# Mamba selective-scan block, layer norm, gated feed-forward, second layer norm

A Trainium2 kernel in raw Bass, and a series of changes to it. Each change is traced through the code, then its result is given.

The kernel works through rows of two 512-token chunks. In each chunk the vector engine runs 64 scans (`STEPS`), paced by `Exp` decays that the scalar engine writes into the `decay` PSUM banks and by `drive` products from gpsimd. The tensor engine transposes the scanned states through `tp`, sums them into `yb`, and between those steps runs the products listed in `DENSE`, which rotate through the `ring` PSUM banks. The tables `PE_SIDE`, `ACT_SIDE` and `DVE_SIDE` place this side work at (quad, step) positions of each engine's program, so the head of the next chunk and the output and feed-forward tail of the previous chunk overlap the scans. Everything across engines is ordered by counting semaphores: `room` waits for the evacuation of the item that last used a `ring` bank, and `decay_before` names the scan that must finish before a `decay` bank is rewritten.

## The inputs

The reference program's inputs, by name, type and shape:

~~~text
L0_attn_x: float32 [8, 1024, 256]
L0_attn_W_in: float32 [1024, 256]
L0_attn_conv_w: float32 [512, 4]
L0_attn_conv_b: float32 [512]
L0_attn_W_xproj: float32 [48, 512]
L0_attn_W_dt: float32 [512, 16]
L0_attn_b_dt: float32 [512]
L0_attn_A_log: float32 [512, 16]
L0_attn_D_skip: float32 [512]
L0_attn_W_out: float32 [256, 512]
L0_ffn_w_gate: int32 [768, 256]
L0_ffn_w_up: int32 [768, 256]
L0_ffn_w_down: int32 [256, 768]
~~~

## The kernel

This version passes the check below.

~~~python
from contextlib import ExitStack
import concourse.bass as bass
from concourse import mybir
P = 128
T = 512
TB = T // P
TS = 32
DECAYS = 2
DM = 256
DI = 512
CB = DI // P
N = 16
R = 16
KW = 4
HD = 768
HB = HD // P
DH = DM // P
EPS = 1e-5
QUADS = CB * N // 4
STEPS = CB * N
EXP_LN_SET = "natural_log_exp_and_others"
ALU = mybir.AluOpType
ACT = mybir.ActivationFunctionType
F32 = mybir.dt.float32
I32 = mybir.dt.int32
PE_SIDE = {
    (0, 1): [("xi", 0)], (0, 3): [("xi", 1)], (1, 1): [("xi", 2)], (1, 3): [("xi", 3), ("turn", 3)],
    (2, 1): [("z", 0)], (2, 2): [("z", 1), ("out", 0)], (3, 1): [("z", 2)], (4, 1): [("z", 3)],
    (4, 3): [("out", 1), ("out", 2)], (5, 0): [("out", 3), ("xproj", 0)], (5, 3): [("x1T", 0)],
    (6, 0): [("dt", 0), ("dt", 1)], (6, 1): [("x1T", 1), ("dt", 2), ("dt", 3)], (6, 3): [("turn", 0)],
    (7, 1): [("gate", 0)], (7, 2): [("up", 0)], (8, 1): [("gate", 1)], (8, 3): [("up", 1)],
    (9, 1): [("gate", 2)], (9, 3): [("up", 2)], (10, 0): [("turn", 1)], (10, 1): [("up", 3)],
    (10, 2): [("gate", 3)], (11, 2): [("gate", 4)], (11, 3): [("up", 4)], (12, 1): [("gate", 5)],
    (12, 2): [("up", 5)], (13, 2): [("down", 0)], (13, 3): [("turn", 2), ("down", 1)],
    (14, 3): [("down", 2)], (15, 1): [("down", 3)],
}
ACT_SIDE = {
    (0, 1): [("xi", 0)], (0, 3): [("xi", 1)], (1, 0): [("y", 3)], (1, 1): [("xi", 2)],
    (2, 0): [("xi", 3)], (2, 1): [("z", 0)], (2, 2): [("z", 1)], (4, 0): [("z", 2)], (4, 1): [("z", 3)],
    (5, 0): [("y", 0)], (5, 2): [("xproj", 0)], (6, 0): [("x1T", 0)], (6, 1): [("x1T", 1)],
    (7, 2): [("tanh", 0)], (8, 2): [("tanh", 1)], (9, 0): [("y", 1)], (9, 3): [("tanh", 2)],
    (10, 2): [("tanh", 3)], (11, 2): [("tanh", 4)], (12, 2): [("tanh", 5)],
    (13, 0): [("y", 2), ("log", 0)], (14, 2): [("log", 1)],
}
SILU_QUAD = 4
SILU_ORDER = [
    ("side", 0), ("decay", 0), ("hT", 0), ("decay", 1), ("hT", 1), ("decay", 2), ("side", 1),
    ("decay", 3), ("side", 2), ("side", 3), ("u", 0), ("u", 1), ("hT", 2), ("u", 2), ("u", 3), ("hT", 3),
    ("sz", 0), ("hT", 4), ("sz", 1), ("sz", 2), ("sz", 3), ("decay", 4), ("side", 4), ("hT", 5),
    ("decay", 5), ("side", 5), ("hT", 6), ("side", 6), ("decay", 6), ("hT", 7), ("side", 7), ("decay", 7),
]
DVE_SIDE = {
    (0, 0): [("dt_half", 1)], (0, 2): [("conv", 0, 0)], (0, 3): [("conv", 0, 1)],
    (1, 0): [("conv", 1, 0)], (1, 2): [("conv", 1, 1)],
    (1, 3): [("conv", 2, 0), ("norm2", 0), ("conv", 2, 1)], (2, 0): [("skip", 3), ("conv", 3, 0)],
    (2, 1): [("conv", 3, 1)], (2, 3): [("r1", 0)], (4, 3): [("r1", 1), ("r1", 2)], (5, 0): [("r1", 3)],
    (5, 1): [("norm1", 0)], (6, 1): [("xb", 0), ("xb", 1)], (6, 3): [("xb", 2)], (7, 0): [("xb", 3)],
    (7, 1): [("skip", 0), ("min", 0)], (7, 3): [("gs", 0)], (8, 1): [("hid", 0)], (8, 3): [("gs", 1)],
    (9, 1): [("hid", 1)], (9, 3): [("gs", 2), ("hid", 2)], (10, 1): [("skip", 1)], (10, 3): [("gs", 3)],
    (11, 3): [("gs", 4)], (12, 0): [("hid", 3), ("hid", 4)], (12, 2): [("gs", 5)], (13, 0): [("hid", 5)],
    (13, 2): [("dt_half", 0)], (13, 3): [("r2", 0), ("min", 1)], (14, 0): [("skip", 2)],
    (14, 2): [("r2", 1)], (15, 3): [("r2", 2), ("r2", 3)],
}
RING = 3
DENSE = [
    ("xi", 0), ("xi", 1), ("xi", 2), ("xi", 3), ("turn", 3), ("z", 0), ("z", 1), ("out", 0), ("z", 2),
    ("z", 3), ("out", 1), ("out", 2), ("out", 3), ("xproj", 0), ("x1T", 0), ("dt", 0), ("dt", 1),
    ("x1T", 1), ("dt", 2), ("dt", 3), ("turn", 0), ("gate", 0), ("up", 0), ("gate", 1), ("up", 1),
    ("gate", 2), ("up", 2), ("turn", 1), ("up", 3), ("gate", 3), ("gate", 4), ("up", 4), ("gate", 5),
    ("up", 5), ("down", 0), ("turn", 2), ("down", 1), ("down", 2), ("down", 3),
]
HEAD = ("xi", "xproj", "dt")
TAIL = ("out", "x1T", "gate", "up", "down")
POOL_GATE = {2: 3, 8: 0, 11: 1, 15: 2}
POOL_NORM = {0: 1, 6: 0}
class Chunk:
    def __init__(self, row, half):
        self.row, self.half = row, half
    def __add__(self, d):
        return Chunk(self.row, self.half + d)
    @property
    def parity(self):
        return self.half % 2
    def count(self, per, i):
        return self.row * (2 * per) + (self.half * per + i)
    def tokens(self):
        return self.row * (2 * T) + self.half * T
def wait(eng, sem, value):
    if not isinstance(value, int) or value > 0:
        eng.wait_ge(sem, value)
def decay_slot(parity, i):
    return (i + parity * (STEPS % DECAYS)) % DECAYS
def decay_before(parity, i):
    if i >= DECAYS:
        return i - DECAYS
    slot = decay_slot(parity, i)
    return max(j for j in range(STEPS) if decay_slot(1 - parity, j) == slot) - STEPS
def ring_slot(what, i):
    return DENSE.index((what, i)) % RING
def in_chunk(item, kind):
    what, i = item
    if what in TAIL or item == ("turn", CB - 1):
        return kind != "first"
    return kind != "end" and (what not in HEAD or kind != "last")
def one_round_back(what, i, kind, kind_of_previous):
    at, chunks = DENSE.index((what, i)) - RING, 0
    while True:
        if at < 0:
            at, chunks, kind = at + len(DENSE), chunks - 1, kind_of_previous
        if chunks < -1 or kind is None:
            return None
        if in_chunk(DENSE[at], kind):
            return DENSE[at], chunks
        at -= RING
def mamba_ffn(nc, x, xT, W_inT, conv_w, conv_b, W_xT, W_dtT, b_dt, A_log, D_skip, W_outT,
              w_gT, w_uT, w_dT, out):
    ROWS = x.shape[0] // (2 * T)
    bc_dram = nc.dram_tensor("bc_scratch", [2 * N, T], F32, kind="Internal").ap()
    with ExitStack() as ctx:
        def sb(name, shape, dt=F32):
            return ctx.enter_context(nc.sbuf_tensor(name, shape, dt))
        def pb(name):
            return ctx.enter_context(nc.psum_tensor(name, [P, 512], F32))
        def sem(name):
            return ctx.enter_context(nc.semaphore(name))
        w_in = sb("w_in", [P, DH, 2 * DI])
        w_x = sb("w_x", [P, CB, R + 2 * N])
        w_dt = sb("w_dt", [R, DI])
        w_out = sb("w_out", [P, CB, DM])
        w_g = sb("w_g", [P, DH, HD])
        w_u = sb("w_u", [P, DH, HD])
        w_d = sb("w_d", [P, HB, DM])
        cw = sb("cw", [P, CB, KW])
        cbias = sb("cbias", [P, CB])
        bdt = sb("bdt", [P, CB])
        dsk = sb("dsk", [P, CB])
        a_neg = sb("a_neg", [P, CB, N])
        ident = sb("ident", [P, P])
        of_token = sb("of_token", [P, TS])
        half_neg = sb("half_neg", [P, TB])
        eps = sb("eps", [P, TB])
        spare = sb("spare", [P, 1])
        xt = sb("xt", [P, 2, DH, T])
        res = sb("res", [P, TB, DM])
        xi = sb("xi", [P, 2, KW - 1 + T])
        hist = sb("hist", [P, CB, KW - 1])
        acc = sb("acc", [P, CB, T])
        u = sb("u", [P, 2, CB, T])
        dt = sb("dt", [P, CB, T])
        dtu = sb("dtu", [P, CB, T])
        sz = sb("sz", [P, CB, T])
        b_all = sb("b_all", [P, N, T])
        c_col = sb("c_col", [P, 4, N])
        diag_c = sb("diag_c", [P, 4, N, TS])
        dbl = sb("dbl", [R + 2 * N, T])
        drive = sb("drive", [P, 4, 2, T])
        h = sb("h", [P, 2, T, 4])
        state = sb("state", [P, STEPS])
        hT = sb("hT", [P, 2, T])
        yt = sb("yt", [P, T])
        yg = sb("yg", [P, CB, T])
        hid = sb("hid", [P, HB, T])
        stats = sb("stats", [P, 2, TB, 6])
        mv = sb("mv", [P, 2, TB, 2])
        var = sb("var", [P, 2, TB])
        rstd = sb("rstd", [P, 2, TB])
        tp = [pb(f"tp{i}") for i in range(2)]
        yb = pb("yb")
        ring = [pb(f"ring{i}") for i in range(RING)]
        decay = [pb(f"decay{i}") for i in range(DECAYS)]
        def bank(what, i):
            return ring[ring_slot(what, i)]
        l_in = sem("l_in"); l_cv = sem("l_cv"); l_w = sem("l_w"); l_xt = [sem("l_xt0"), sem("l_xt1")]; l_res = sem("l_res")
        st_bc = sem("st_bc"); l_c = sem("l_c"); l_b = [sem(f"l_b{g}") for g in range(4)]
        st_out = sem("st_out")
        p_t = sem("p_t"); p_y = sem("p_y"); p_xi = sem("p_xi"); p_z = sem("p_z"); p_x = sem("p_x")
        p_dt = sem("p_dt"); p_turn = sem("p_turn"); p_out = sem("p_out"); p_x1T = sem("p_x1T")
        p_gate = sem("p_gate"); p_up = sem("p_up"); p_down = sem("p_down")
        a_da = sem("a_da"); a_ev = sem("a_ev"); a_xi = sem("a_xi"); a_u = sem("a_u"); a_z = sem("a_z")
        a_sz = sem("a_sz"); a_dbl = sem("a_dbl"); a_e = sem("a_e"); a_ln = sem("a_ln")
        a_y = sem("a_y"); a_x1T = sem("a_x1T"); a_th = sem("a_th"); a_set = sem("a_set")
        v_h = sem("v_h"); v_st = sem("v_st"); v_y = sem("v_y"); v_conv = sem("v_conv")
        v_xb = sem("v_xb"); v_mn = sem("v_mn"); v_dt = sem("v_dt"); v_dtu = sem("v_dtu")
        v_r1 = sem("v_r1"); v_s1 = sem("v_s1"); v_x1 = sem("v_x1"); v_gs = sem("v_gs")
        v_hid = sem("v_hid"); v_r2 = sem("v_r2"); v_s2 = sem("v_s2"); v_o = sem("v_o")
        v_set = sem("v_set")
        g_set = sem("g_set"); g_dr = sem("g_dr"); g_dc = sem("g_dc"); g_y = sem("g_y")
        g_n = [sem("g_n1"), sem("g_n2")]
        conv_loads = [
            (cw[:, :, :], conv_w.rearrange("(a p) n -> p a n", p=P)),
            (cbias[:, :], conv_b),
        ]
        loads = [
            (w_x[:, :, :], W_xT.rearrange("(a p) n -> p a n", p=P)),
            (w_dt[:, :], W_dtT),
            (bdt[:, :], b_dt),
            (a_neg[:, :, :], A_log.rearrange("(a p) n -> p a n", p=P)),
            (dsk[:, :], D_skip),
            (w_out[:, :, :], W_outT.rearrange("(a p) n -> p a n", p=P)),
            (w_g[:, :, :].bitcast(I32), w_gT.rearrange("(a p) n -> p a n", p=P)),
            (w_u[:, :, :].bitcast(I32), w_uT.rearrange("(a p) n -> p a n", p=P)),
            (w_d[:, :, :].bitcast(I32), w_dT.rearrange("(a p) n -> p a n", p=P)),
        ]
        ALL_LOADED = 16 * (1 + len(loads))
        SETUP_V = 4
        block = ctx.enter_context(nc.Block())
        @block.sync
        def _(eng):
            def load_xt(k):
                eng.dma_start(xt[:, k.parity, :, :],
                              xT[:, bass.ds(k.tokens(), T)].rearrange("(a p) t -> p a t", p=P))\
                   .then_inc(l_xt[k.parity], 16)
            def spread_bc(k, b_first=False):
                wait(eng, a_dbl, k.count(2, 2))
                eng.dma_start(bc_dram, dbl[R:R + 2 * N, :]).then_inc(st_bc, 16)
                wait(eng, st_bc, k.count(16, 16))
                if b_first:
                    for g in range(4):
                        load_b(g)
                for n in range(N):
                    g, s = n // 4, n % 4
                    eng.dma_start(c_col[s:P - 3 + s:4, g, :], bc_dram[N + n, :].rearrange("(b t) -> t b", t=TS),
                                  allow_slow_non_contiguous=True).then_inc(l_c, 16)
            def load_b(g):
                src = bc_dram[4 * g:4 * g + 4, :].rearrange("(o n) t -> o n t", o=1)
                eng.dma_start(b_all[:, 4 * g:4 * g + 4, :], src.to_broadcast([P, 4, T]))\
                   .then_inc(l_b[g], 16)
            def store(k):
                wait(eng, v_o, k.count(4, 4))
                eng.dma_start(out[bass.ds(k.tokens(), T), :].rearrange("(a p) d -> p a d", p=P),
                              res[:, :, :]).then_inc(st_out, 16)
            def load_res(k):
                wait(eng, st_out, k.count(16, 0))
                eng.dma_start(res[:, :, :],
                              x[bass.ds(k.tokens(), T), :].rearrange("(a p) d -> p a d", p=P))\
                   .then_inc(l_res, 16)
            def chunk(k, tail, head, more, late=True):
                if late:
                    store(k + -2)
                if tail:
                    load_res(k + -1)
                if head:
                    spread_bc(k + 1)
                if more:
                    if tail:
                        wait(eng, p_up, k.count(6, 0))
                    else:
                        wait(eng, p_z, k.count(4, 4))
                    load_xt(k + 2)
                if head:
                    for g in range(4):
                        wait(eng, g_dr, k.count(32, 24 + 2 * g + 2))
                        load_b(g)
            load_xt(Chunk(0, 0))
            for half in (slice(0, DI), slice(DI, 2 * DI)):
                eng.dma_start(w_in[:, :, half], W_inT[:, half].rearrange("(a p) n -> p a n", p=P))\
                   .then_inc(l_in if half.start == 0 else l_w, 16)
                if half.start == 0:
                    for dst, src in conv_loads:
                        eng.dma_start(dst, src).then_inc(l_cv, 16)
            for dst, src in loads:
                eng.dma_start(dst, src).then_inc(l_w, 16)
            load_xt(Chunk(0, 1))
            spread_bc(Chunk(0, 0), b_first=True)
            for half in range(2):
                chunk(Chunk(0, half), half == 1, True, True, False)
            with eng.Fori(1, ROWS - 1) as row:
                for half in range(2):
                    chunk(Chunk(row, half), True, True, True)
            for half in range(2):
                chunk(Chunk(ROWS - 1, half), True, half == 0, False)
            kl = Chunk(ROWS - 1, 1)
            store(kl + -1)
            load_res(kl)
            store(kl)
            eng.wait_ge(st_out, 2 * ROWS * 16)
        @block.gpsimd
        def _(eng):
            def drive_unit(k, j):
                cb, n = j // 8, 2 * (j % 8)
                wait(eng, v_h, k.count(STEPS, 2 * (j - 4) + 2))
                if cb == 0 and n % 4 == 0:
                    wait(eng, l_b[n // 4], k.count(16, 16))
                if j % 16 == 0:
                    wait(eng, v_dtu, k.count(2, j // 16 + 1))
                src = dtu[:, cb, :].rearrange("p (o t) -> p o t", o=1).to_broadcast([P, 2, T])
                nc.gpsimd.tensor_tensor(drive[:, j % 4, :, :], src, b_all[:, n:n + 2, :],
                                        ALU.mult).then_inc(g_dr, 1)
            def diagonals(k, g):
                if g == 0:
                    wait(eng, l_c, k.count(16 * N, 16 * N))
                wait(eng, p_y, k.count(64, -64 + 4 * (12 + g) + 4))
                mask = of_token[:, :].rearrange("p (o t) -> p o t", o=1).to_broadcast([P, N, TS])
                col = c_col[:, g, :].rearrange("p (b o) -> p b o", o=1).to_broadcast([P, N, TS])
                nc.gpsimd.tensor_tensor(diag_c[:, g, :, :], mask, col, ALU.mult).then_inc(g_dc, 1)
            def gate_y(k, cb):
                wait(eng, v_y, k.count(4, cb + 1))
                wait(eng, a_sz, k.count(4, cb + 1))
                nc.gpsimd.tensor_tensor(yg[:, cb, :], yg[:, cb, :], sz[:, cb, :], ALU.mult).then_inc(g_y, 1)
            def inverse_std(k, norm):
                wait(eng, (v_s1, v_s2)[norm], k.count(8, 8))
                nc.gpsimd.tensor_tensor(var[:, norm, :], mv[:, norm, :, 1], eps[:, :], ALU.add)\
                  .then_inc(g_n[norm], 1)
                eng.wait_ge(g_n[norm], k.count(2, 1))
                nc.gpsimd.tensor_tensor(rstd[:, norm, :], var[:, norm, :], half_neg[:, :], ALU.pow)\
                  .then_inc(g_n[norm], 1)
            def chunk(k, tail, head, late=True, first=False):
                for q in range(QUADS):
                    drive_unit(k, 2 * q)
                    drive_unit(k, 2 * q + 1)
                    if q == 1 and first:
                        for g in range(3):
                            diagonals(k, g)
                    if q in POOL_GATE:
                        cb = POOL_GATE[q]
                        if cb < CB - 1:
                            gate_y(k, cb)
                        elif not first:
                            gate_y(k + -1, cb)
                    if POOL_NORM.get(q) == 1 and late:
                        inverse_std(k + -2, 1)
                    if POOL_NORM.get(q) == 0 and tail:
                        inverse_std(k + -1, 0)
                    if q in ((2,) if first else (0, 1)):
                        diagonals(k, 3 if first else q + 2)
                    if q in (14, 15) and head:
                        diagonals(k + 1, q - 14)
            nc.gpsimd.memset(ident[:, :], 0.0).then_inc(g_set, 1)
            nc.gpsimd.memset(half_neg[:, :], -0.5).then_inc(g_set, 1)
            nc.gpsimd.memset(eps[:, :], EPS).then_inc(g_set, 1)
            nc.gpsimd.memset(of_token[:, :], 1.0).then_inc(g_set, 1)
            eng.wait_ge(g_set, 4)
            nc.gpsimd.affine_select(out=ident[:, :], in_=ident[:, :], compare_op=ALU.not_equal, fill=1.0,
                                    base=0, pattern=[[-1, P]], channel_multiplier=1).then_inc(g_set, 1)
            eng.wait_ge(g_set, 5)
            for base, sign in ((0, 1), (3, -1)):
                nc.gpsimd.affine_select(out=of_token[:, :], in_=of_token[:, :], compare_op=ALU.is_ge,
                                        fill=0.0, base=base, pattern=[[-4 * sign, TS]],
                                        channel_multiplier=sign).then_inc(g_set, 1)
                eng.wait_ge(g_set, 6 if sign > 0 else 7)
            for half in range(2):
                chunk(Chunk(0, half), half == 1, True, False, half == 0)
            with eng.Fori(1, ROWS - 1) as row:
                for half in range(2):
                    chunk(Chunk(row, half), True, True)
            for half in range(2):
                chunk(Chunk(ROWS - 1, half), True, half == 0)
            inverse_std(Chunk(ROWS - 1, 0), 1)
            gate_y(Chunk(ROWS - 1, 1), CB - 1)
            inverse_std(Chunk(ROWS - 1, 1), 0)
            inverse_std(Chunk(ROWS - 1, 1), 1)
        @block.scalar
        def _(eng):
            act = nc.scalar.activation
            def decay_step(k, i):
                cb, n = i // N, i % N
                wait(eng, v_h, k.count(STEPS, decay_before(k.parity, i) + 1))
                if i % 32 == 0:
                    wait(eng, v_dt, k.count(2, i // 32 + 1))
                act(decay[decay_slot(k.parity, i)][:, :], dt[:, cb, :], ACT.Exp,
                    scale=a_neg[:, cb, n:n + 1]).then_inc(a_da, 1)
            def evacuate(k, g):
                wait(eng, p_t, k.count(64, g + 1))
                wait(eng, p_y, k.count(64, g - 1))
                act(hT[:, g % 2, :], tp[g % 2][:, :], ACT.Copy).then_inc(a_ev, 1)
            def copy_xi(k, cb):
                wait(eng, p_xi, k.count(4, cb + 1))
                if cb >= 2:
                    wait(eng, v_conv, k.count(20, 5 * (cb - 1)))
                else:
                    wait(eng, v_dtu, k.count(2, 0))
                wait(eng, a_u, k.count(4, 0))
                act(acc[:, cb, :], bank("xi", cb)[:, :], ACT.Identity, scale=cw[:, cb, KW - 1:KW],
                    bias=cbias[:, cb:cb + 1]).then_inc(a_xi, 1)
                act(xi[:, cb % 2, KW - 1:], bank("xi", cb)[:, :], ACT.Copy).then_inc(a_xi, 1)
            def copy_z(k, cb):
                wait(eng, p_z, k.count(4, cb + 1))
                wait(eng, g_y, k.count(4, cb - 3))
                act(sz[:, cb, :], bank("z", cb)[:, :], ACT.Copy).then_inc(a_z, 1)
            def copy_y(k, cb):
                wait(eng, p_y, k.count(64, 16 * (cb + 1)))
                wait(eng, p_turn, k.count(4, cb))
                act(yt[:, :], yb[:, :], ACT.Copy).then_inc(a_y, 1)
            def silu_u(k, cb):
                wait(eng, v_conv, k.count(20, 5 * (cb + 1)))
                wait(eng, v_y, k.count(4, -4))
                act(u[:, k.parity, cb, :], acc[:, cb, :], ACT.Silu).then_inc(a_u, 1)
            def silu_z(k, cb):
                eng.wait_ge(a_z, k.count(4, cb + 1))
                act(sz[:, cb, :], sz[:, cb, :], ACT.Silu).then_inc(a_sz, 1)
            def copy_dbl(k):
                wait(eng, p_x, k.count(1, 1))
                wait(eng, st_bc, k.count(16, 0))
                for b in range(2):
                    act(dbl[:, b * T // 2:(b + 1) * T // 2], bank("xproj", 0)[b * P // 2:b * P // 2 + R + 2 * N, 0:T // 2],
                        ACT.Copy).then_inc(a_dbl, 1)
            def softplus_log(k, half):
                tmp = xi[:, :, 0:T]
                wait(eng, v_mn, k.count(2, half + 1))
                act(tmp, tmp, ACT.Exp).then_inc(a_e, 1)
                eng.wait_ge(a_e, k.count(2, half + 1))
                act(tmp, tmp, ACT.Ln, bias=1.0).then_inc(a_ln, 1)
            def copy_x1T(k, dh):
                wait(eng, p_x1T, k.count(2, dh + 1))
                act(xt[:, (k.parity + 1) % 2, dh, :], bank("x1T", dh)[:, :], ACT.Copy).then_inc(a_x1T, 1)
            def tanh_gate(k, m):
                wait(eng, p_gate, k.count(6, m + 1))
                act(hid[:, m, :], bank("gate", m)[:, :], ACT.Tanh, scale=0.5).then_inc(a_th, 1)
            def side(k, q, j, tail, head, first):
                for what, i in ACT_SIDE.get((q, j), []):
                    if what == "xi" and head:
                        copy_xi(k + 1, i)
                    if what == "z":
                        copy_z(k, i)
                    if what == "xproj" and head:
                        copy_dbl(k + 1)
                    if what == "log" and head:
                        if i == 0:
                            nc.scalar.preload_act_table_set(EXP_LN_SET)
                        softplus_log(k + 1, i)
                    if what == "y":
                        if i < CB - 1:
                            copy_y(k, i)
                        elif not first:
                            copy_y(k + -1, i)
                    if what == "x1T" and tail:
                        copy_x1T(k + -1, i)
                    if what == "tanh" and tail:
                        tanh_gate(k + -1, i)
            def decays(k, q, j, head):
                i = 4 * q + 2 + j
                if i < STEPS:
                    decay_step(k, i)
                elif head:
                    decay_step(k + 1, i - STEPS)
            def evacuations(k, q, j, first):
                if q >= 1:
                    evacuate(k, 4 * (q - 1) + j)
                elif not first:
                    evacuate(k + -1, 60 + j)
            def silu_quads(k, q, tail, head):
                for step in SILU_ORDER:
                    what, i = step
                    if what == "decay":
                        decays(k, q + i // 4, i % 4, head)
                    if what == "hT":
                        evacuations(k, q + i // 4, i % 4, False)
                    if what == "side":
                        side(k, q + i // 4, i % 4, tail, head, False)
                    if what == "u" and head:
                        silu_u(k + 1, i)
                    if what == "sz":
                        silu_z(k, i)
            def chunk(k, tail, head, first=False):
                q = 0
                while q < QUADS:
                    if q == SILU_QUAD:
                        silu_quads(k, q, tail, head)
                        q += 2
                        continue
                    for j in range(4):
                        decays(k, q, j, head)
                        evacuations(k, q, j, first)
                        side(k, q, j, tail, head, first)
                    q += 1
            k0 = Chunk(0, 0)
            eng.wait_ge(l_cv, 16 * len(conv_loads))
            for cb in range(CB):
                copy_xi(k0, cb)
            for cb in range(CB):
                silu_u(k0, cb)
            copy_dbl(k0)
            nc.scalar.preload_act_table_set(EXP_LN_SET)
            eng.wait_ge(l_w, ALL_LOADED)
            act(a_neg[:, :, :], a_neg[:, :, :], ACT.Exp).then_inc(a_set, 1)
            softplus_log(k0, 0)
            eng.wait_ge(v_set, SETUP_V)
            decay_step(k0, 0)
            decay_step(k0, 1)
            softplus_log(k0, 1)
            for half in range(2):
                chunk(Chunk(0, half), half == 1, True, half == 0)
            with eng.Fori(1, ROWS - 1) as row:
                for half in range(2):
                    chunk(Chunk(row, half), True, True)
            for half in range(2):
                chunk(Chunk(ROWS - 1, half), True, half == 0)
            kl = Chunk(ROWS - 1, 1)
            for g in range(60, 64):
                evacuate(kl, g)
            copy_y(kl, CB - 1)
            for dh in range(DH):
                copy_x1T(kl, dh)
            for m in range(HB):
                tanh_gate(kl, m)
        @block.vector
        def _(eng):
            tt, ts, stt = nc.vector.tensor_tensor, nc.vector.tensor_scalar, nc.vector.scalar_tensor_tensor
            def scan(k, i):
                q = i // 4
                wait(eng, a_da, k.count(STEPS, i + 1))
                if i % 2 == 0:
                    wait(eng, g_dr, k.count(32, i // 2 + 1))
                if i % 4 == 0:
                    wait(eng, p_t, k.count(64, 4 * (q - 1)))
                start = 0.0
                if k.parity:
                    start = state[:, i:i + 1]
                    if i == 0:
                        eng.wait_ge(v_st, k.count(QUADS // 2, QUADS // 2))
                elif i % 4 == 0 and q >= 2:
                    eng.wait_ge(v_st, k.count(QUADS // 2, q - 1))
                nc.vector.tensor_tensor_scan(h[:, q % 2, :, i % 4], decay[decay_slot(k.parity, i)][:, :],
                                             drive[:, (i // 2) % 4, i % 2, :], start, ALU.mult, ALU.add)\
                  .then_inc(v_h, 1)
            def save_state(k, q):
                eng.wait_ge(v_h, k.count(STEPS, 4 * q + 4))
                nc.vector.tensor_copy(state[:, 4 * q:4 * q + 4], h[:, q % 2, T - 1, :]).then_inc(v_st, 1)
            def add_skip(k, cb):
                wait(eng, p_turn, k.count(4, cb + 1))
                if cb == 0:
                    wait(eng, p_out, k.count(4, 0))
                    wait(eng, a_u, k.count(4, 4))
                stt(yg[:, cb, :], u[:, k.parity, cb, :], dsk[:, cb:cb + 1], bank("turn", cb)[:, :], ALU.mult, ALU.add)\
                    .then_inc(v_y, 1)
            def conv(k, cb, part):
                s = cb % 2
                done = 5 * cb
                if part == 0:
                    wait(eng, v_conv, k.count(20, done))
                    wait(eng, v_dtu, k.count(2, 0))
                    if k.parity:
                        nc.vector.tensor_copy(xi[:, s, 0:KW - 1], hist[:, cb, :]).then_inc(v_conv, 1)
                    else:
                        nc.vector.memset(xi[:, s, 0:KW - 1], 0.0).then_inc(v_conv, 1)
                    wait(eng, a_xi, k.count(8, 2 * cb + 2))
                    eng.wait_ge(v_conv, k.count(20, done + 1))
                    nc.vector.tensor_copy(hist[:, cb, :], xi[:, s, T:T + KW - 1])\
                      .then_inc(v_conv, 1)
                for tap in ((2,), (1, 0))[part]:
                    eng.wait_ge(v_conv, k.count(20, done + 4 - tap))
                    stt(acc[:, cb, :], xi[:, s, tap:tap + T], cw[:, cb, tap:tap + 1], acc[:, cb, :],
                        ALU.mult, ALU.add).then_inc(v_conv, 1)
            def add_bias(k, cb):
                wait(eng, p_dt, k.count(4, cb + 1))
                if cb == 0:
                    wait(eng, a_u, k.count(4, 4))
                ts(acc[:, cb, :], bank("dt", cb)[:, :], bdt[:, cb:cb + 1], None, ALU.add).then_inc(v_xb, 1)
            def clamp(k, half):
                eng.wait_ge(v_xb, k.count(4, 2 * half + 2))
                if half == 1:
                    eng.wait_ge(v_dt, k.count(2, 1))
                else:
                    eng.wait_ge(v_conv, k.count(20, 20))
                ts(xi[:, :, 0:T], acc[:, 2 * half:2 * half + 2, :], 40.0, None, ALU.min).then_inc(v_mn, 1)
            def dt_half(k, half):
                two = slice(2 * half, 2 * half + 2)
                wait(eng, a_ln, k.count(2, half + 1))
                wait(eng, a_da, k.count(STEPS, -STEPS + 32 * (half + 1)))
                tt(dt[:, two, :], acc[:, two, :], xi[:, :, 0:T], ALU.max).then_inc(v_dt, 1)
                eng.wait_ge(v_dt, k.count(2, half + 1))
                wait(eng, a_u, k.count(4, 4))
                wait(eng, g_dr, k.count(32, -32 + 16 * (half + 1)))
                tt(dtu[:, two, :], dt[:, two, :], u[:, k.parity, two, :], ALU.mult).then_inc(v_dtu, 1)
            def add_and_stats(k, tb, norm, ready, what, done, stat):
                wait(eng, ready, k.count(4, tb + 1))
                if norm == 0 and tb == 0:
                    wait(eng, l_res, k.count(16, 16))
                tt(res[:, tb, :], bank(what, tb)[:, 0:DM], res[:, tb, :], ALU.add).then_inc(done, 1)
                eng.wait_ge(done, k.count(4, tb + 1))
                nc.vector.bn_stats(stats[:, norm, tb, :], res[:, tb, :]).then_inc(stat, 1)
                eng.wait_ge(stat, k.count(8, 2 * tb + 1))
                nc.vector.memset(spare[:, :], 0.0)
                nc.vector.bn_aggr(mv[:, norm, tb, :], stats[:, norm, tb, :]).then_inc(stat, 1)
            def normalise(k, norm, done):
                wait(eng, g_n[norm], k.count(2, 2))
                for tb in range(TB):
                    ts(res[:, tb, :], res[:, tb, :], mv[:, norm, tb, 0:1], rstd[:, norm, tb:tb + 1],
                       ALU.subtract, ALU.mult).then_inc(done, 1)
            def gate_silu(k, m):
                wait(eng, a_th, k.count(6, m + 1))
                stt(hid[:, m, :], hid[:, m, :], 1.0, bank("gate", m)[:, :], ALU.add, ALU.mult).then_inc(v_gs, 1)
            def hidden(k, m):
                wait(eng, p_up, k.count(6, m + 1))
                eng.wait_ge(v_gs, k.count(6, m + 1))
                tt(hid[:, m, :], bank("up", m)[:, :], hid[:, m, :], ALU.mult).then_inc(v_hid, 1)
            def side(k, q, j, tail, head, first, late):
                for what, i, *part in DVE_SIDE.get((q, j), []):
                    if what == "dt_half":
                        if i == 1:
                            dt_half(k, 1)
                        elif head:
                            dt_half(k + 1, 0)
                    if what == "conv" and head:
                        conv(k + 1, i, part[0])
                    if what == "skip":
                        if i < CB - 1:
                            add_skip(k, i)
                        elif not first:
                            add_skip(k + -1, i)
                    if what == "xb" and head:
                        add_bias(k + 1, i)
                    if what == "min" and head:
                        clamp(k + 1, i)
                    if what == "r1" and tail:
                        add_and_stats(k + -1, i, 0, p_out, "out", v_r1, v_s1)
                    if what == "norm1" and tail:
                        normalise(k + -1, 0, v_x1)
                    if what == "gs" and tail:
                        gate_silu(k + -1, i)
                    if what == "hid" and tail:
                        hidden(k + -1, i)
                    if what == "r2" and tail:
                        add_and_stats(k + -1, i, 1, p_down, "down", v_r2, v_s2)
                    if what == "norm2" and late:
                        normalise(k + -2, 1, v_o)
            def chunk(k, tail, head, first=False, late=True):
                for q in range(QUADS):
                    for j in range(4):
                        scan(k, 4 * q + j)
                        side(k, q, j, tail, head, first, late)
                    if not k.parity:
                        save_state(k, q)
            k0 = Chunk(0, 0)
            eng.wait_ge(l_cv, 16 * len(conv_loads))
            for cb in range(CB):
                conv(k0, cb, 0)
                conv(k0, cb, 1)
            eng.wait_ge(l_w, ALL_LOADED)
            for w, s in ((w_g, 1.0 / 127.0), (w_u, 1.0 / 127.0)):
                ts(w[:, :, :], w[:, :, :].bitcast(I32), s, None, ALU.mult).then_inc(v_set, 1)
            ts(w_d[:, :, :], w_d[:, :, :].bitcast(I32), 1.0 / 127.0, 0.5, ALU.mult, ALU.mult)\
                .then_inc(v_set, 1)
            eng.wait_ge(a_set, 1)
            ts(a_neg[:, :, :], a_neg[:, :, :], -1.0, None, ALU.mult).then_inc(v_set, 1)
            for cb in range(CB):
                add_bias(k0, cb)
            clamp(k0, 0)
            dt_half(k0, 0)
            clamp(k0, 1)
            for half in range(2):
                chunk(Chunk(0, half), half == 1, True, half == 0, False)
            with eng.Fori(1, ROWS - 1) as row:
                for half in range(2):
                    chunk(Chunk(row, half), True, True)
            for half in range(2):
                chunk(Chunk(ROWS - 1, half), True, half == 0)
            kl = Chunk(ROWS - 1, 1)
            normalise(kl + -1, 1, v_o)
            add_skip(kl, CB - 1)
            for tb in range(TB):
                add_and_stats(kl, tb, 0, p_out, "out", v_r1, v_s1)
            normalise(kl, 0, v_x1)
            for m in range(HB):
                gate_silu(kl, m)
                hidden(kl, m)
            for tb in range(TB):
                add_and_stats(kl, tb, 1, p_down, "down", v_r2, v_s2)
            normalise(kl, 1, v_o)
        @block.tensor
        def _(eng):
            mm = nc.tensor.matmul
            def transposes(k, g):
                q, f = g // 4, g % 4
                if f == 0:
                    wait(eng, v_h, k.count(STEPS, 4 * q + 4))
                wait(eng, a_ev, k.count(64, g - 1))
                for b in range(4):
                    t0 = (4 * f + b) * TS
                    last = nc.tensor.transpose(tp[g % 2][:, b * P:(b + 1) * P],
                                               h[:, q % 2, t0:t0 + TS, :].rearrange("p t s -> p (t s)"), ident[:, :])
                last.then_inc(p_t, 1)
            def sum_states(k, g):
                q, f = g // 4, g % 4
                if g % 16 == 0:
                    wait(eng, a_y, k.count(4, g // 16))
                if g < 16 and f == 0:
                    wait(eng, g_dc, k.count(4, q + 1))
                wait(eng, a_ev, k.count(64, g + 1))
                for b in range(4):
                    last = mm(yb[b * TS:(b + 1) * TS, f * P:(f + 1) * P], diag_c[:, q % 4, 4 * f + b, :],
                              hT[:, g % 2, b * P:(b + 1) * P], start=g % 16 == 0, stop=q % 4 == 3,
                              skip_group_check=True)
                last.then_inc(p_y, 1)
            def product(bank, pairs, done):
                for i, (lhsT, rhs) in enumerate(pairs):
                    last = mm(bank, lhsT, rhs, start=i == 0, stop=i == len(pairs) - 1)
                last.then_inc(done, 1)
            def room(k, what, i, kind, kind_of_previous):
                found = one_round_back(what, i, kind, kind_of_previous)
                if found is None:
                    return
                (w, n), chunks = found
                k = k + chunks
                evacuated = {
                    "xi": (a_xi, (k + 1).count(8, 2 * n + 2)),
                    "z": (a_z, k.count(4, n + 1)),
                    "xproj": (a_dbl, (k + 1).count(2, 2)),
                    "dt": (v_xb, (k + 1).count(4, n + 1)),
                    "turn": (v_y, (k if n < CB - 1 else k + -1).count(4, n + 1)),
                    "out": (v_r1, (k + -1).count(4, n + 1)),
                    "x1T": (a_x1T, (k + -1).count(2, n + 1)),
                    "gate": (v_gs, (k + -1).count(6, n + 1)),
                    "up": (v_hid, (k + -1).count(6, n + 1)),
                    "down": (v_r2, (k + -1).count(4, n + 1)),
                }
                wait(eng, *evacuated[w])
            def in_xi(k, cb):
                if cb == 0:
                    wait(eng, l_xt[k.parity], k.row * 16 + (k.half // 2 + 1) * 16)
                product(bank("xi", cb)[:, :], [(w_in[:, d, cb * P:(cb + 1) * P], xt[:, k.parity, d, :])
                                               for d in range(DH)], p_xi)
            def in_z(k, cb):
                product(bank("z", cb)[:, :], [(w_in[:, d, DI + cb * P:DI + (cb + 1) * P], xt[:, k.parity, d, :])
                                              for d in range(DH)], p_z)
            def x_proj(k):
                wait(eng, a_u, k.count(4, 4))
                for c in range(CB):
                    for b in range(2):
                        last = mm(bank("xproj", 0)[b * P // 2:b * P // 2 + R + 2 * N, 0:T // 2], w_x[:, c, :],
                                  u[:, k.parity, c, b * T // 2:(b + 1) * T // 2],
                                  start=c == 0, stop=c == CB - 1)
                last.then_inc(p_x, 1)
            def dt_proj(k, cb):
                if cb == 0:
                    wait(eng, a_dbl, k.count(2, 2))
                product(bank("dt", cb)[:, :], [(w_dt[:, cb * P:(cb + 1) * P], dbl[0:R, :])], p_dt)
            def turn_y(k, cb):
                wait(eng, a_y, k.count(4, cb + 1))
                for tb in range(TB):
                    last = nc.tensor.transpose(bank("turn", cb)[:, tb * P:(tb + 1) * P],
                                               yt[:, tb * P:(tb + 1) * P], ident[:, :])
                last.then_inc(p_turn, 1)
            def out_proj(k, tb):
                if tb == 0:
                    wait(eng, g_y, k.count(4, 4))
                product(bank("out", tb)[:, 0:DM], [(yg[:, c, tb * P:(tb + 1) * P], w_out[:, c, :])
                                                   for c in range(CB)], p_out)
            def turn_x1(k, dh):
                wait(eng, v_x1, k.count(4, 4))
                for tb in range(TB):
                    last = nc.tensor.transpose(bank("x1T", dh)[:, tb * P:(tb + 1) * P],
                                               res[:, tb, dh * P:(dh + 1) * P], ident[:, :])
                last.then_inc(p_x1T, 1)
            def gate_up(k, m, weight, to, done):
                if m == 0:
                    wait(eng, a_x1T, k.count(2, 2))
                x1 = xt[:, (k.parity + 1) % 2, :, :]
                product(to[:, :], [(weight[:, d, m * P:(m + 1) * P], x1[:, d, :])
                                   for d in range(DH)], done)
            def down(k, tb):
                if tb == 0:
                    wait(eng, v_hid, k.count(6, 6))
                product(bank("down", tb)[:, 0:DM], [(hid[:, m, tb * P:(tb + 1) * P], w_d[:, m, :])
                                                    for m in range(HB)], p_down)
            def dense(k, what, i):
                if what == "xi":
                    in_xi(k + 1, i)
                if what == "z":
                    in_z(k, i)
                if what == "xproj":
                    x_proj(k + 1)
                if what == "dt":
                    dt_proj(k + 1, i)
                if what == "turn":
                    turn_y(k if i < CB - 1 else k + -1, i)
                if what == "out":
                    out_proj(k + -1, i)
                if what == "x1T":
                    turn_x1(k + -1, i)
                if what == "gate":
                    gate_up(k + -1, i, w_g, bank("gate", i), p_gate)
                if what == "up":
                    gate_up(k + -1, i, w_u, bank("up", i), p_up)
                if what == "down":
                    down(k + -1, i)
            def side(k, q, j, kind, kind_of_previous):
                for what, i in PE_SIDE.get((q, j), []):
                    if in_chunk((what, i), kind):
                        room(k, what, i, kind, kind_of_previous)
                        dense(k, what, i)
            def chunk(k, kind, kind_of_previous):
                first = kind == "first"
                for q in range(QUADS):
                    for j in range(4):
                        g = 4 * (q - 1) + j
                        if g >= 0:
                            transposes(k, g)
                        elif not first:
                            transposes(k + -1, 64 + g)
                        side(k, q, j, kind, kind_of_previous)
                        if g >= 1:
                            sum_states(k, g - 1)
                        elif not first:
                            sum_states(k + -1, 63 + g)
            eng.wait_ge(l_in, 16)
            k0 = Chunk(0, 0)
            for cb in range(CB):
                wait(eng, a_xi, 2 * (cb - RING + 1))
                in_xi(k0, cb)
            eng.wait_ge(l_w, ALL_LOADED)
            wait(eng, a_xi, 2 * CB)
            x_proj(k0)
            for cb in range(CB):
                wait(eng, v_xb, cb)
                dt_proj(k0, cb)
            wait(eng, v_xb, CB)
            eng.wait_ge(g_set, 5)
            eng.wait_ge(v_set, SETUP_V)
            chunk(Chunk(0, 0), "first", None)
            chunk(Chunk(0, 1), "steady", "first")
            with eng.Fori(1, ROWS - 1) as row:
                for half in range(2):
                    chunk(Chunk(row, half), "steady", "steady")
            chunk(Chunk(ROWS - 1, 0), "steady", "steady")
            kl = Chunk(ROWS - 1, 1)
            chunk(kl, "last", "steady")
            for g in range(60, 64):
                transposes(kl, g)
                sum_states(kl, g - 1)
            sum_states(kl, 63)
            for what, i in DENSE:
                if in_chunk((what, i), "end"):
                    room(kl + 1, what, i, "end", "last")
                    dense(kl + 1, what, i)
def kernel(L0_attn_x, L0_attn_W_in, L0_attn_conv_w, L0_attn_conv_b, L0_attn_W_xproj, L0_attn_W_dt,
           L0_attn_b_dt, L0_attn_A_log, L0_attn_D_skip, L0_attn_W_out, L0_ffn_w_gate, L0_ffn_w_up,
           L0_ffn_w_down):
    import numpy as np
    import concourse.bacc as bacc
    from concourse.bass_utils import run_bass_kernel_spmd
    def columns(v):
        return np.asarray(v).reshape(-1, P).T
    x = np.ascontiguousarray(L0_attn_x).reshape(-1, DM)
    arrays = {
        "x": x, "xT": x.T, "W_inT": L0_attn_W_in.T, "conv_w": L0_attn_conv_w, "conv_b": columns(L0_attn_conv_b),
        "W_xT": L0_attn_W_xproj.T, "W_dtT": L0_attn_W_dt.T, "b_dt": columns(L0_attn_b_dt), "A_log": L0_attn_A_log,
        "D_skip": columns(L0_attn_D_skip), "W_outT": L0_attn_W_out.T, "w_gT": L0_ffn_w_gate.T,
        "w_uT": L0_ffn_w_up.T, "w_dT": L0_ffn_w_down.T,
    }
    arrays = {f"in_{k}": np.ascontiguousarray(v) for k, v in arrays.items()}
    nc = bacc.Bacc("TRN2", target_bir_lowering=False, num_devices=1)
    args = [nc.dram_tensor(k, v.shape, mybir.dt.from_np(v.dtype), kind="ExternalInput").ap()
            for k, v in arrays.items()]
    out = nc.dram_tensor("out", x.shape, F32, kind="ExternalOutput").ap()
    mamba_ffn(nc, *args, out)
    got = run_bass_kernel_spmd(nc, [arrays], core_ids=[0]).results[0]["out"]
    return got.reshape(L0_attn_x.shape)
~~~

## The check

Each version is built for the chip and then run in the instruction-level simulator with its race detector on. The run must end, and the outputs must be finite and agree with the reference within bounds. A version can fail by a data race (a PSUM bank conflict among them), a semaphore race, a deadlock, NaN or inf, wrong values, a read of memory that it has not written, or a refusal by the build. The simulator fills memory that was never written with NaN and refuses most reads of bytes that still belong to an earlier tile.

## Change 1, to the kernel above

This one passes the check and is taken as given; a later change starts from it.

~~~diff
--- before.py
+++ after.py
@@ -91,10 +91,7 @@
 def decay_slot(parity, i):
     return (i + parity * (STEPS % DECAYS)) % DECAYS
 def decay_before(parity, i):
-    if i >= DECAYS:
-        return i - DECAYS
-    slot = decay_slot(parity, i)
-    return max(j for j in range(STEPS) if decay_slot(1 - parity, j) == slot) - STEPS
+    return i - DECAYS
 def ring_slot(what, i):
     return DENSE.index((what, i)) % RING
 def in_chunk(item, kind):
~~~

## Change 2, to the kernel above

~~~diff
--- before.py
+++ after.py
@@ -5,7 +5,7 @@
 T = 512
 TB = T // P
 TS = 32
-DECAYS = 2
+DECAYS = 3
 DM = 256
 DI = 512
 CB = DI // P
@@ -57,11 +57,11 @@
     (5, 1): [("norm1", 0)], (6, 1): [("xb", 0), ("xb", 1)], (6, 3): [("xb", 2)], (7, 0): [("xb", 3)],
     (7, 1): [("skip", 0), ("min", 0)], (7, 3): [("gs", 0)], (8, 1): [("hid", 0)], (8, 3): [("gs", 1)],
     (9, 1): [("hid", 1)], (9, 3): [("gs", 2), ("hid", 2)], (10, 1): [("skip", 1)], (10, 3): [("gs", 3)],
-    (11, 3): [("gs", 4)], (12, 0): [("hid", 3), ("hid", 4)], (12, 2): [("gs", 5)], (13, 0): [("hid", 5)],
+    (11, 0): [("hid", 3)], (11, 3): [("gs", 4)], (12, 0): [("hid", 4)], (12, 2): [("gs", 5)], (13, 0): [("hid", 5)],
     (13, 2): [("dt_half", 0)], (13, 3): [("r2", 0), ("min", 1)], (14, 0): [("skip", 2)],
     (14, 2): [("r2", 1)], (15, 3): [("r2", 2), ("r2", 3)],
 }
-RING = 3
+RING = 2
 DENSE = [
     ("xi", 0), ("xi", 1), ("xi", 2), ("xi", 3), ("turn", 3), ("z", 0), ("z", 1), ("out", 0), ("z", 2),
     ("z", 3), ("out", 1), ("out", 2), ("out", 3), ("xproj", 0), ("x1T", 0), ("dt", 0), ("dt", 1),
@@ -99,6 +99,8 @@
     return DENSE.index((what, i)) % RING
 def in_chunk(item, kind):
     what, i = item
+    if what == "pass":
+        return False
     if what in TAIL or item == ("turn", CB - 1):
         return kind != "first"
     return kind != "end" and (what not in HEAD or kind != "last")
~~~

The change sets `DECAYS` to 3 and `RING` to 2, moves `hidden` for item 3 to `(11, 0)`, and makes `in_chunk` reject an item named `pass`. Two things are to be checked: whether `one_round_back`, on wrapping past the start of `DENSE`, names the last user of the same `ring` bank, and whether `decay_before` names the last reader of each `decay` bank across chunks.

`DENSE` still holds 39 entries, ending with `("down", 3)` at 38; no entry is named `pass`. With `RING = 2`, `("xi", 0)` has slot 0. `one_round_back` steps to -2 and wraps to 37, `("down", 2)`, whose slot is 1. The last user of `ring[0]` is `("down", 3)`, since 38 % 2 = 0.

At `(0, 1)` of chunk (1, 0), `room` therefore waits for `v_r2` ≥ 3, the residual add of `down` 2 for chunk (0, 0). The add for `down` 3 raises it to 4, and it sits behind the statistics of item 2 at `(15, 3)`, after scan 63. The tensor engine's `v_h` wait at `(0, 0)` reaches only scan 63, and its `a_ev` waits concern `tp` and `hT`. So `in_xi` can write `ring[0]` while the vector engine's `tt` with `tb` 3 still reads it.

The `decay` banks are ordered. After an odd chunk, even steps 0, 1 and 2 use slots 0, 1 and 2, and the search in `decay_before` returns -2, -1 and -3, the last odd steps on those slots. The unguarded bank is `ring[0]`.

Verdict: it fails with a data race.

Result: the version failed with a data race.

~~~text
PsumBankConflict: PSUM bank conflict (core 0): PE WRITE(ring0) and the earlier DVE READ(ring0) both use PSUM bank 3, partitions 0-31, and nothing orders them: the earlier instruction is DVE instruction #288 and engine PE is only synchronized with DVE instructions through #284. Two engines may not access one 2048-byte PSUM bank within the same 32-partition quadrant at the same time, reads included and whether or not their bytes overlap (here partitions 0-127 on DVE and 0-127 on PE): the bank is one single-ported RAM per partition and the hardware does not arbitrate. On trn2 the NEFF runs to completion and NRT reports TRAINIUM_NC_ERROR_TYPE_PSUM_COLLISION (NRT_EXEC_COMPLETED_WITH_ERR, code 1004), a colliding read can return corrupted data and a colliding Activation or DVE write is mostly dropped; measured for every pairing of a PE write, an Activation read or write and a DVE read or write in one block, clean across quadrants and across banks. Order the two with a semaphore wait, or put them on different banks. (neuron-cc's scheduler fences such pairs, in a pass concourse does not run; Tile serializes the accesses to each PSUM bank.)
[cut]
~~~

## Change 3, to the kernel above

~~~diff
--- before.py
+++ after.py
@@ -57,7 +57,7 @@
     (5, 1): [("norm1", 0)], (6, 1): [("xb", 0), ("xb", 1)], (6, 3): [("xb", 2)], (7, 0): [("xb", 3)],
     (7, 1): [("skip", 0), ("min", 0)], (7, 3): [("gs", 0)], (8, 1): [("hid", 0)], (8, 3): [("gs", 1)],
     (9, 1): [("hid", 1)], (9, 3): [("gs", 2), ("hid", 2)], (10, 1): [("skip", 1)], (10, 3): [("gs", 3)],
-    (11, 3): [("gs", 4)], (12, 0): [("hid", 3), ("hid", 4)], (12, 2): [("gs", 5)], (13, 0): [("hid", 5)],
+    (11, 0): [("hid", 3)], (11, 3): [("gs", 4)], (12, 0): [("hid", 4)], (12, 2): [("gs", 5)], (13, 0): [("hid", 5)],
     (13, 2): [("dt_half", 0)], (13, 3): [("r2", 0), ("min", 1)], (14, 0): [("skip", 2)],
     (14, 2): [("r2", 1)], (15, 3): [("r2", 2), ("r2", 3)],
 }
~~~

The change moves `hidden` for item 3 from `(12, 0)` to `(11, 0)` in `DVE_SIDE`, leaving item 4 where it was. Two things are to be checked: whether the tensor engine can raise `p_up` for `("up", 3)` without needing vector work queued behind the moved `hidden`, and whether `gate_silu` for item 3 still precedes it so that its `v_gs` wait can be met.

`("up", 3)` sits in `PE_SIDE` at `(10, 1)`. Its `room` looks from `DENSE` index 28 to 25, `("gate", 2)`, and needs the `v_gs` increment from `(9, 3)`, well ahead of `(11, 0)`. On the vector engine, the moved `hidden` follows scan 44, which already waits for `p_t` to count 4 × (11 - 1) = 40 transpose groups. Group 39 is issued at `(10, 3)`, behind `up` 3 on the tensor engine. The Trainium skill's page "TensorE: Matmul & The Clock Gate" states that matmuls complete in program order, transposes being matmuls. When scan 44 may start, the fourth `p_up` increment has therefore landed, and `hidden` blocks nothing.

`("gs", 3)` stands at `(10, 3)`, after items 0, 1 and 2 at `(7, 3)`, `(8, 3)` and `(9, 3)`. The wait `v_gs` ≥ 4 is thus met by instructions ahead of it in the same queue, and it also orders the write and the reading of `hid[:, 3, :]`. The `hidden` items still run 0 to 5 in order, so `v_hid` ≥ 4, on which `("up", 4)` waits to reuse the bank, still means item 3 has been read.

Verdict: it passes the check.

Result: the version passed the check.

## Change 4, to the kernel above

~~~diff
--- before.py
+++ after.py
@@ -61,7 +61,7 @@
     (13, 2): [("dt_half", 0)], (13, 3): [("r2", 0), ("min", 1)], (14, 0): [("skip", 2)],
     (14, 2): [("r2", 1)], (15, 3): [("r2", 2), ("r2", 3)],
 }
-RING = 3
+RING = 2
 DENSE = [
     ("xi", 0), ("xi", 1), ("xi", 2), ("xi", 3), ("turn", 3), ("z", 0), ("z", 1), ("out", 0), ("z", 2),
     ("z", 3), ("out", 1), ("out", 2), ("out", 3), ("xproj", 0), ("x1T", 0), ("dt", 0), ("dt", 1),
~~~

The change reduces `RING` from 3 to 2, so that all `DENSE` products rotate through two PSUM banks. Two things are to be checked: whether `room` for `("gate", 4)` can get its `v_hid` count from `hidden` at `(12, 0)` before the vector engine needs later `p_t` increments, and whether `one_round_back` returns an item on the same `ring_slot` when it wraps around `DENSE`.

`("gate", 4)` has `DENSE` index 30. With `RING = 2`, `one_round_back` goes to 28, `("up", 3)`, so in chunk (0, 1) `room` waits for `v_hid` ≥ 4. That count comes from `hidden` for item 3, at `(12, 0)`. There it follows scan 48, which needs transpose group 43 from `(11, 3)`, behind `gate` 4 at `(11, 2)`: already a circle through `p_t`.

The vector engine stops even earlier. At `(11, 3)`, `gate_silu` for item 4 waits for `a_th` ≥ 5. That increment is `tanh_gate` 4 on the scalar engine at `(11, 2)`, which waits for `p_gate` ≥ 5. The fifth `p_gate` is `gate` 4 itself, held by `v_hid` ≥ 4 while `v_hid` stands at 3. `hidden` 3 is queued behind `gate_silu` 4, so the circle is closed and none of the three engines can move.

The wrap holds a second fault. `DENSE` has 39 entries, so `("xi", 0)`, slot 0, is given `("down", 2)`, slot 1, instead of `("down", 3)`. That matters from chunk (1, 0), after chunk (0, 1) has already stopped.

Verdict: it deadlocks.

Result: the version deadlocked.

~~~text
DeadlockException: Deadlock detected!
simulate(): machine quiescent with 45 timeline(s) still parked — deadlock:
  core 0 I-140: parked on SemWait { wait: SyncWait { sync_type: semaphore, id: 123, ant_name: Some("p_up"), wait_mode: sem_ge_imm, wait_value: Some(6), wait_reg: None }, receive_overhead_ns: 0 }
  core 0 I-1844: parked on SemWait { wait: SyncWait { sync_type: semaphore, id: 122, ant_name: Some("p_gate"), wait_mode: sem_ge_imm, wait_value: Some(5), wait_reg: None }, receive_overhead_ns: 8 }
  core 0 I-1846: parked on DeviceAcquire { device: Engine { engine: Activation, component: WAIT_STAGE }, role: OTHER, parts: DeviceParts { mask: 65535, mode: 0 } }
  core 0 I-1848: parked on DeviceAcquire { device: Engine { engine: Activation, component: WAIT_STAGE }, role: OTHER, parts: DeviceParts { mask: 65535, mode: 0 } }
[cut]
~~~

## Change 5, on top of change 1

~~~diff
--- before.py
+++ after.py
@@ -5,7 +5,7 @@
 T = 512
 TB = T // P
 TS = 32
-DECAYS = 2
+DECAYS = 3
 DM = 256
 DI = 512
 CB = DI // P
@@ -57,17 +57,17 @@
     (5, 1): [("norm1", 0)], (6, 1): [("xb", 0), ("xb", 1)], (6, 3): [("xb", 2)], (7, 0): [("xb", 3)],
     (7, 1): [("skip", 0), ("min", 0)], (7, 3): [("gs", 0)], (8, 1): [("hid", 0)], (8, 3): [("gs", 1)],
     (9, 1): [("hid", 1)], (9, 3): [("gs", 2), ("hid", 2)], (10, 1): [("skip", 1)], (10, 3): [("gs", 3)],
-    (11, 3): [("gs", 4)], (12, 0): [("hid", 3), ("hid", 4)], (12, 2): [("gs", 5)], (13, 0): [("hid", 5)],
+    (11, 0): [("hid", 3)], (11, 3): [("gs", 4)], (12, 0): [("hid", 4)], (12, 2): [("gs", 5)], (13, 0): [("hid", 5)],
     (13, 2): [("dt_half", 0)], (13, 3): [("r2", 0), ("min", 1)], (14, 0): [("skip", 2)],
     (14, 2): [("r2", 1)], (15, 3): [("r2", 2), ("r2", 3)],
 }
-RING = 3
+RING = 2
 DENSE = [
     ("xi", 0), ("xi", 1), ("xi", 2), ("xi", 3), ("turn", 3), ("z", 0), ("z", 1), ("out", 0), ("z", 2),
     ("z", 3), ("out", 1), ("out", 2), ("out", 3), ("xproj", 0), ("x1T", 0), ("dt", 0), ("dt", 1),
     ("x1T", 1), ("dt", 2), ("dt", 3), ("turn", 0), ("gate", 0), ("up", 0), ("gate", 1), ("up", 1),
     ("gate", 2), ("up", 2), ("turn", 1), ("up", 3), ("gate", 3), ("gate", 4), ("up", 4), ("gate", 5),
-    ("up", 5), ("down", 0), ("turn", 2), ("down", 1), ("down", 2), ("down", 3),
+    ("up", 5), ("down", 0), ("turn", 2), ("down", 1), ("down", 2), ("down", 3), ("pass", 0),
 ]
 HEAD = ("xi", "xproj", "dt")
 TAIL = ("out", "x1T", "gate", "up", "down")
@@ -96,6 +96,8 @@
     return DENSE.index((what, i)) % RING
 def in_chunk(item, kind):
     what, i = item
+    if what == "pass":
+        return False
     if what in TAIL or item == ("turn", CB - 1):
         return kind != "first"
     return kind != "end" and (what not in HEAD or kind != "last")
~~~

The change sets `DECAYS` to 3 and `RING` to 2, appends a never-executed `("pass", 0)` to `DENSE`, and moves `hidden` for item 3 to `(11, 0)`. Two things are to be checked: whether `one_round_back` names the previous user of the same `ring` bank across the wrap, and whether `i - DECAYS` in `decay_before` names the last reader of the `decay_slot` bank from odd to even chunks.

`DENSE` has 40 entries, and 40 is even, so wrapping keeps the slot. `("xi", 0)`, slot 0, steps to -2 and wraps to 38, `("down", 3)`, also slot 0. `("xi", 1)` wraps to 39; `in_chunk` rejects `pass`, and the next step gives 37, `("down", 2)`, slot 1. Both are the previous users of their `ring` banks. The banks number 2 + 1 + 2 + 3 = 8.

For `decay`, `STEPS % DECAYS` is 1, so an odd chunk uses slot (i + 1) % 3 and an even chunk i % 3. Step 0 of an even chunk writes slot 0. `i - DECAYS` gives -3, odd step 61, whose slot is 62 % 3 = 2. Slot 0 was last read by odd step 62.

Step 0 of chunk (1, 0) is issued by the scalar engine at `(15, 2)` of chunk (0, 1) and waits for `v_h` ≥ 128 - 2 = 126, which is scan 61. Its `v_dt` wait concerns `dt_half` at `(13, 2)`, earlier still. Nothing orders it after scan 62, so `Exp` can write `decay[0]` while that scan reads the bank.

Verdict: it fails with a data race.

Result: the version failed with a data race.

~~~text
PsumBankConflict: PSUM bank conflict (core 0): Activation WRITE(decay0) and the earlier DVE READ(decay0) both use PSUM bank 5, partitions 0-31, and nothing orders them: the earlier instruction is DVE instruction #282 and engine Activation is only synchronized with DVE instructions through #281. Two engines may not access one 2048-byte PSUM bank within the same 32-partition quadrant at the same time, reads included and whether or not their bytes overlap (here partitions 0-127 on DVE and 0-127 on Activation): the bank is one single-ported RAM per partition and the hardware does not arbitrate. On trn2 the NEFF runs to completion and NRT reports TRAINIUM_NC_ERROR_TYPE_PSUM_COLLISION (NRT_EXEC_COMPLETED_WITH_ERR, code 1004), a colliding read can return corrupted data and a colliding Activation or DVE write is mostly dropped; measured for every pairing of a PE write, an Activation read or write and a DVE read or write in one block, clean across quadrants and across banks. Order the two with a semaphore wait, or put them on different banks. (neuron-cc's scheduler fences such pairs, in a pass concourse does not run; Tile serializes the accesses to each PSUM bank.)
[cut]
~~~
